# A change to a kernel

A Trainium2 kernel in raw Bass. Each change is traced through the code before it is run; then its result is given, and at the end why.

## The inputs

From the reference program:

~~~python
kernel_name = 'mk_gps_d1_gnn_r32_d4ed6f'
~~~

The reference program's inputs, by name, type and shape:

~~~text
x: float32 [3125, 256]
src: int32 [50000]
dst: int32 [50000]
L0_gnn_Wq: float32 [256, 256]
L0_gnn_bq: float32 [256]
L0_gnn_Wk: float32 [256, 256]
L0_gnn_bk: float32 [256]
L0_gnn_Wv: float32 [256, 256]
L0_gnn_bv: float32 [256]
L0_gnn_Wskip: float32 [256, 256]
L0_gnn_bskip: float32 [256]
L0_gnn_gamma: float32 [256]
L0_gnn_beta: float32 [256]
L0_mix_Wq: float32 [4, 256, 256]
L0_mix_Wk: float32 [4, 256, 256]
L0_mix_Wv: float32 [4, 256, 256]
L0_mix_Wo: float32 [4, 256, 256]
L0_mix_bo: float32 [4, 256]
L0_mix_ln1_g: float32 [4, 256]
L0_mix_ln1_b: float32 [4, 256]
L0_mix_W1: float32 [4, 256, 1024]
L0_mix_b1: float32 [4, 1024]
L0_mix_W2: float32 [4, 1024, 256]
L0_mix_b2: float32 [4, 256]
L0_mix_ln2_g: float32 [4, 256]
L0_mix_ln2_b: float32 [4, 256]
L0_ffn_attention_mask: float32 [8, 1, 1, 128]
L0_ffn_wr: float32 [256, 1]
L0_ffn_br: float32 [1]
L0_ffn_w1: float32 [256, 1024]
L0_ffn_b1: float32 [1024]
L0_ffn_w2: float32 [1024, 256]
L0_ffn_b2: float32 [256]
~~~

## The kernel

This version passes the check below. Parts that the changes do not touch are left out, as marked.

~~~python
import concourse.bass as bass
from concourse import mybir
from contextlib import ExitStack
F32 = mybir.dt.float32
I32 = mybir.dt.int32
ALU = mybir.AluOpType
ACT = mybir.ActivationFunctionType
AX = mybir.AxisListType
N, E, HID, HEADS, LAYERS, FF = 3125, 50000, 256, 8, 4, 1024
DH = HID // HEADS
P = 125
NT = N // P
G = 5
NG = NT // G
C = HID // 128
KC = FF // 128
EPP = E // P
T = 5
NB = EPP // T
VW = DH + 1
AW = HEADS * VW
TW = AW + HEADS
W7 = T + 2
KVW = HID + AW
NO_RUN = E
BIG = 1e30
EPS = 1e-5
GNN_SCALE = float(DH) ** -0.5
MIX_SCALE = float(DH) ** -0.25
CONSTS = 4 + 4
KEPT = max(1, int(0.5 * N)) - 1
RSQRT_SEED = float(0x5F3759DF)
class Order:
    def __init__(self, engine, sem):
        self.engine, self.sem, self.base, self.n = engine, sem, 0, 0
    def mark(self, instruction):
        self.n += 1
        instruction.then_inc(self.sem, 1)
        return self.n
    def need(self, n):
        self.engine.wait_ge(self.sem, self.base + n)
    def link(self, instruction):
        self.need(self.mark(instruction))
def gps_kernel(nc, A, out):
    ctx = ExitStack()
    with ctx:
        def sb(name, shape, dt=F32):
            return ctx.enter_context(nc.sbuf_tensor(name, shape, dt))
        def sem(name):
            return ctx.enter_context(nc.semaphore(name))
        def dram(name, shape):
            return nc.dram_tensor(name, shape, F32, kind="Internal").ap()
        kv_tab = dram("kv_tab", [N, KVW])
        q_tab = dram("q_tab", [N, HID])
        log = dram("log", [E + 2, TW])
        dst_tab = dram("dst_tab", [P, EPP])
        skip_d = dram("skip_d", [N, HID])
        xn_d = dram("xn_d", [N, HID])
        w_d = dram("w_d", [NT, P])
        xm = sb("xm", [P, NT, HID])
        qe = sb("qe", [P, NT, HID])
        kst = sb("kst", [P, NT, HID])
        vst = sb("vst", [P, NT, AW])
        vmix = vst[:, :, :].rearrange("p n (c f) -> p n c f", c=C)
        vgnn = vst[:, :, :].rearrange("p n (h f) -> p n h f", h=HEADS)
        KV = sb("KV", [P, 2, T, KVW])
        QWB = sb("QWB", [P, N])
        ring = QWB[:, 0:G * HID].rearrange("p (j f) -> p j f", j=G)
        Q = QWB[:, 0:2 * T * HID].rearrange("p (k t f) -> p k t f", k=2, t=T)
        S = sb("S", [P, 2, T, TW])
# ... lines 71 to 90 left out
        xh = sb("xh", [P, G, HID])
# ... lines 92 to 115 left out
        ident = sb("ident", [128, 128])
# ... lines 117 to 123 left out
        rstd = sb("rstd", [P, NT])
        nmr = sb("nmr", [P, NT])
# ... lines 126 to 129 left out
        kmx_b = sb("kmx_b", [P, HID])
        iota_row, lower = kmx[:, 0:P], kmx[:, P:2 * P]
# ... lines 132 to 136 left out
        BD = sb("BD", [128, C, 128])
        BDT = sb("BDT", [128, C, 128])
        dg = BDT
        hd = sb("hd", [P, TW])
        carried = hd[:, 0:AW]
        keys = sb("keys", [P, 4, HEADS])
        K2, V2 = w_o[0:HEADS, 0, 0:2 * P], w_o[0:HEADS, 1, 0:2 * P]
        F2, M2 = m_sb[0:HEADS, 0, 0:2 * P], m_sb[0:HEADS, 1, 0:2 * P]
        pen2 = BDT[0:HEADS, :, :].rearrange("h c n -> h (c n)")[:, 0:2 * P + 1]
        fac = sb("fac", [P, 2, HEADS])
        key_tile = sb("key_tile", [P, 2, NT])
        wcol = s40[:, 0:NT]
        wrow = kmx_b[0:NT, 0:P]
        cnt = BDT[0:P, :, :].rearrange("p c n -> p (c n)")[:, 0:3 * NT].rearrange("p (s n) -> p s n", s=3)
        kv_flat = KV[:, :, :, :].rearrange("p a t f -> p (a t f)")
        first_row = QWB[:, G * HID:G * HID + P]
        compared = kv_flat[:, 0:N].rearrange("p (n q) -> p n q", n=NT)
        dst_rows = kv_flat[:, 0:G * EPP].rearrange("p (j t) -> p j t", j=G)
        dst_junk = kv_flat[:, G * EPP:(G + 1) * EPP]
        fl = kv_flat[:, 0:G * TW].rearrange("p (j f) -> p j f", j=G)
        agg = QWB[:, 0:G * AW]
        mean = QWB[:, G * AW:G * AW + G * HID]
        dots = mean.rearrange("p (j f) -> p j f", j=G)
        junk = KV[:, :, :, :].rearrange("p a t f -> p (a t f)")[:, 0:N]
        bank = [ctx.enter_context(nc.psum_tensor(f"bank{i}", [128, 512], F32)) for i in range(8)]
        def psT(j):
            return bank[j % 2][:, 0:C * P].rearrange("p (c n) -> p c n", c=C)
        def psQ(j):
            return bank[2 + j % 2][0:P, 0:HID]
        def psKV(j):
            return bank[4 + j % 2][0:P, :]
        def psQK(j):
            return bank[2 + j % 2][0:P, :]
        def psVS(j):
            return bank[4 + j % 2][0:P, :]
        def psY(j):
            return bank[6 + j % 2][0:P, 0:HID]
        def psH(j, half):
            return bank[2 + 2 * (j % 2) + half][:, 0:4 * P].rearrange("p (k n) -> p k n", k=4)
        def psC(c):
            return bank[2 + c][:, 0:129]
        def psB(j):
            return bank[2 + j % 2][0:P, 0:AW]
        psX, psM = bank[7], bank[4]
# ... lines 181 to 185 left out
        xh_ready, pt_done, hT_ready = sem("xh_ready"), sem("transposed_plus_5"), sem("hT_ready_plus_2")
# ... lines 187 to 191 left out
        e_prep, e_gath, e_logits_used, e_used, e_logit, e_exp, e_state, e_scat, e_idx = (
            sem("edge_tables_ready"), [sem(f"gathered{k}") for k in range(2)],
            sem("queries_used_plus_2"), sem("keys_and_values_used_plus_2"),
            sem("logits_ready"), sem("weights_ready"), sem("sums_ready"), [sem(f"scattered{k}_plus_16") for k in range(2)],
            sem("indices_copied"))
# ... lines 197 to 205 left out
        h_done, hg_ok, y_done, y_free = sem("hidden_done"), sem("gelu_done_plus_1"), sem("ffn_done"), sem("ffn_read_plus_2")
        hd_in, hd_used = sem("first_runs_loaded"), sem("boundary_ready")
        b_t, b_k, b_m, b_f, b_d, b_e = sem("keys_transposed"), sem("keys_ready"), sem("maxima_found"), sem("maxima_transposed"), sem("factor_logits_ready"), sem("factors_ready")
        x_in, xn_in, skip_in = sem("x_reloaded"), sem("normalised_x_reloaded"), sem("skips_reloaded")
        f_run = [sem(f"runs_gathered{j}") for j in range(G)]
        f_used, oh_ok, oh_ps = sem("runs_summed_plus_5"), sem("onehots_ready"), sem("boundary_sums_plus_1")
        f_pre, f_gelu, f_xmx, x1_ok = sem("gnn_out_ready_plus_1"), sem("gnn_gelu_done"), sem("residuals_added"), sem("x1_normalised")
        y_norm, y_normed, x1_norm = sem("gnn_layer_norm_ready"), sem("gnn_rows_normalised"), sem("x1_layer_norm_ready")
        xx_ok = sem("x1_used")
        w_ok, w_t, w_row, w_st, w_b = sem("w_ready"), sem("w_transposed"), sem("w_row_ready"), sem("w_stored"), sem("w_spread")
        f_y, o_ok, o_st = sem("ffn_rows_ready"), sem("out_ready"), sem("out_stored")
        dve_order, act_order, pool_order = sem("dve_order"), sem("act_order"), sem("pool_order")
        x_v = A["x"].rearrange("(n p) f -> p n f", p=P)
        out_v = out.rearrange("(n p) f -> p n f", p=P)
        kv_v = kv_tab.rearrange("(n p) f -> p n f", p=P)
        q_v = q_tab.rearrange("(n p) f -> p n f", p=P)
        skip_v = skip_d.rearrange("(n p) f -> p n f", p=P)
        xn_v = xn_d.rearrange("(n p) f -> p n f", p=P)
        log_v = log[0:E, :].rearrange("(p t) f -> p t f", p=P)
        def row(v):
            return v.rearrange("(a n) -> a n", a=1)
        PER_LAYER = 3 * NT
        def w_a(L, i):
            return L * PER_LAYER + i + NT
        def w_c1(L, i):
            return L * PER_LAYER + i + 2 * NT
        def w_c2(L, i):
            return L * PER_LAYER + i + 3 * NT
        def w_f(i):
            return i + NT + LAYERS * PER_LAYER
        def settle(engine):
            engine.sem_inc(waited, 1)
        def groups(engine, body):
            with engine.Fori(0, NG - 1) as g:
                body(g, False)
            body(NG - 1, True)
        block = ctx.enter_context(nc.Block())
        @block.sync
        def _(sp):
            sp.dma_start(dst_i[:, :], A["dst"].rearrange("(p t) -> p t", p=P)).then_inc(s_dst, 16)
            for g in range(NG):
                sp.dma_start(xm[:, g * G:(g + 1) * G, :], x_v[:, g * G:(g + 1) * G, :]).then_inc(s_x[g], 16)
            for i, w in enumerate(("L0_gnn_Wq", "L0_gnn_Wk", "L0_gnn_Wv", "L0_gnn_Wskip")):
                sp.dma_start(w_big[:, :, i * HID:(i + 1) * HID], A[w].rearrange("(c k) n -> k c n", k=128)).then_inc(s_wg, 16)
            for i, b in enumerate(("L0_gnn_bq", "L0_gnn_bk", "L0_gnn_bv", "L0_gnn_bskip")):
                sp.dma_start(gnn_b[:, i * HID:(i + 1) * HID], row(A[b]).to_broadcast([P, HID])).then_inc(s_wg, 16)
            sp.dma_start(src_i[:, :], A["src"].rearrange("(p t) -> p t", p=P)).then_inc(s_idx, 16)
            sp.wait_ge(d_f, 1)
            sp.dma_start(dst_tab, dst_f[:, :]).then_inc(d_st, 16)
            for t, (g_, b_) in ((ln1, ("L0_mix_ln1_g", "L0_mix_ln1_b")), (ln2, ("L0_mix_ln2_g", "L0_mix_ln2_b"))):
                for i, v in enumerate((g_, b_)):
                    sp.dma_start(t[:, i, :, :], A[v].rearrange("l (c k) -> k l c", k=128), allow_slow_non_contiguous=True).then_inc(s_const, 16)
            sp.dma_start(b1_mix[:, :, :], A["L0_mix_b1"].rearrange("l (c k) -> k l c", k=128), allow_slow_non_contiguous=True).then_inc(s_const, 16)
            sp.dma_start(b1_ffn[:, :], A["L0_ffn_b1"].rearrange("(c k) -> k c", k=128), allow_slow_non_contiguous=True).then_inc(s_const, 16)
            sp.dma_start(b2_row[:, :], row(A["L0_ffn_b2"])).then_inc(s_const, 16)
            sp.dma_start(br_b[:, :], row(A["L0_ffn_br"]).to_broadcast([P, 1])).then_inc(s_const, 16)
            with sp.Fori(0, NG) as g:
                sp.wait_ge(gp_free, g * G + G + 2)
                settle(sp)
                sp.wait_ge(xh_copied, g * G + G + G)
                settle(sp)
                sp.dma_start(q_v[:, bass.ds(g * G, G), :], qe[:, bass.ds(g * G, G), :]).then_inc(gp_stored, 16)
                sp.dma_start(kv_v[:, bass.ds(g * G, G), 0:HID], kst[:, bass.ds(g * G, G), :]).then_inc(gp_stored, 16)
                sp.dma_start(kv_v[:, bass.ds(g * G, G), HID:KVW], vst[:, bass.ds(g * G, G), :]).then_inc(gp_stored, 16)
                sp.dma_start(xn_v[:, bass.ds(g * G, G), :], xm[:, bass.ds(g * G, G), :]).then_inc(gp_stored, 16)
                sp.dma_start(skip_v[:, bass.ds(g * G, G), :], ring[:, :, :]).then_inc(gp_stored, 16)
            with sp.Fori(0, LAYERS) as L:
                sp.wait_ge(ctx_done, L + 1)
                for i, w in enumerate(("L0_mix_Wq", "L0_mix_Wk", "L0_mix_Wv")):
                    sp.dma_start(w_qkv[:, :, i * HID:(i + 1) * HID], A[w][bass.ds(L, 1), :, :].rearrange("l (c k) n -> k (l c) n", k=128)).then_inc(s_wqkv, 16)
                sp.wait_ge(m_ok, L + 1)
                sp.dma_start(w_o[:, :, :], A["L0_mix_Wo"][bass.ds(L, 1), :, :].rearrange("l (c k) n -> k (l c) n", k=128)).then_inc(s_wo, 16)
                sp.dma_start(bo_b[:, :], A["L0_mix_bo"][bass.ds(L, 1), :].to_broadcast([DH, HID])).then_inc(s_wo, 16)
                sp.wait_ge(gp_done, NT)
                sp.wait_ge(y_free, L * NT + 2)
                sp.dma_start(w_big[:, :, :], A["L0_mix_W1"][bass.ds(L, 1), :, :].rearrange("l (c k) n -> k (l c) n", k=128)).then_inc(s_w1, 16)
                sp.dma_start(w_down[:, :, :], A["L0_mix_W2"][bass.ds(L, 1), :, :].rearrange("l (c k) n -> k (l c) n", k=128)).then_inc(s_w2, 16)
                sp.dma_start(b2_b[:, :], A["L0_mix_b2"][bass.ds(L, 1), :].to_broadcast([P, HID])).then_inc(s_w2, 16)
            sp.wait_ge(ctx_done, LAYERS + 1)
            for i, v in enumerate(("L0_gnn_gamma", "L0_gnn_beta")):
                sp.dma_start(vecs[:, i, :], row(A[v]).to_broadcast([P, HID])).then_inc(s_vec, 16)
            sp.dma_start(vecs[:, 2, :], A["L0_ffn_wr"].rearrange("n a -> a n").to_broadcast([P, HID])).then_inc(s_vec, 16)
            sp.dma_start(kst[:, :, :], xn_v).then_inc(xn_in, 16)
            sp.dma_start(vst[:, :, 0:HID], skip_v).then_inc(skip_in, 16)
            sp.wait_ge(at_free, LAYERS * NT + 2)
            sp.dma_start(qe[:, :, :], x_v).then_inc(x_in, 16)
            sp.wait_ge(y_free, LAYERS * NT + 2)
            sp.dma_start(w_big[:, :, :], A["L0_ffn_w1"].rearrange("(c k) n -> k c n", k=128)).then_inc(s_w1, 16)
            sp.dma_start(w_down[:, :, :], A["L0_ffn_w2"].rearrange("(c k) n -> k c n", k=128)).then_inc(s_w2, 16)
            sp.wait_ge(w_row, 1)
            sp.dma_start(w_d, wrow[:, :]).then_inc(w_st, 16)
            sp.wait_ge(w_st, 16)
            sp.dma_start(QWB[:, :], w_d.rearrange("n p -> (n p)").rearrange("(a f) -> a f", a=1).to_broadcast([P, N])).then_inc(w_b, 16)
            with sp.Fori(0, NG) as g:
                sp.wait_ge(o_ok, g + 1)
                sp.dma_start(out_v[:, bass.ds(g * G, G), :], vst[:, bass.ds(g * G, G), 0:HID]).then_inc(o_st, 16)
            sp.wait_ge(o_st, 16 * NG)
        @block.gpsimd
        def _(gp):
            order = Order(gp, pool_order)
            gp.memset(ident[:, :], 0.0).then_inc(gn, 1)
            gp.memset(ones[:, :], 1.0).then_inc(gn, 1)
            gp.memset(zeros[:, :], 0.0)
            gp.memset(hd[:, 0:AW], 0.0).then_inc(gn, 1)
            gp.memset(hd[:, AW:TW], -BIG).then_inc(gn, 1)
            gp.wait_ge(gn, 4)
            gp.iota(iota_tile[:, :], pattern=[[P, NT]], base=0, channel_multiplier=0, allow_small_or_imprecise_dtypes=True).then_inc(gn, 1)
            gp.iota(part_base[:, :], pattern=[[0, 1]], base=0, channel_multiplier=EPP, allow_small_or_imprecise_dtypes=True).then_inc(gn, 1)
            gp.iota(node[:, :], pattern=[[P, NT]], base=0, channel_multiplier=1, allow_small_or_imprecise_dtypes=True).then_inc(gn, 1)
            gp.affine_select(out=ident[:, :], in_=ident[:, :], compare_op=ALU.not_equal, fill=1.0, base=0,
                             pattern=[[-1, 128]], channel_multiplier=1).then_inc(gn, 1)
            def gather(b, k, between=None):
# ... lines 318 to 321 left out
                for t in range(T):
                    gp.indirect_dma_start(out=Q[:, k, t, :], out_offset=None, in_=q_tab,
                                          in_offset=bass.IndirectOffsetOnAxis(ap=idx[:, k, 1, t:t + 1], axis=0)).then_inc(e_gath[k], 16)
                if between:
                    between()
                gp.wait_ge(e_used, b + 1)
                settle(gp)
                for t in range(T):
                    gp.indirect_dma_start(out=KV[:, k, t, :], out_offset=None, in_=kv_tab,
                                          in_offset=bass.IndirectOffsetOnAxis(ap=idx[:, k, 0, t:t + 1], axis=0)).then_inc(e_gath[k], 16)
            def store(b, k):
                gp.wait_ge(e_state, b + 1)
                settle(gp)
                gp.dma_start(log_v[:, bass.ds(b * T, T), :], S[:, k, :, :]).then_inc(e_scat[k], 16)
# ... lines 336 to 355 left out
            PER = 2 * 2
            start = order.n
            def turn(r, more=True, between=None):
                order.base, order.n = start + r * PER, 0
                for k in range(2):
                    if more:
                        gather(2 * r + 2 + k, k, between if k == 0 else None)
                    store(2 * r + k, k)
            def bias(L, g):
                gp.wait_ge(xh_ready, w_c2(L, g * G + G - 1) + 1)
                settle(gp)
                for j in range(G):
                    ins = gp.tensor_tensor(xm[:, g * G + j, :], xm[:, g * G + j, :], b2_b[:, :], ALU.add)
                ins.then_inc(b2_ok, 1)
            def layer(L, more):
# ... lines 371 to 376 left out
                with gp.Fori(0, NG) as g:
                    for j in range(G):
                        i = g * G + j
                        gp.wait_ge(pt_done, w_c1(L, i) + 1)
                        settle(gp)
                        gp.tensor_tensor(xh[:, j, :].rearrange("p (h d) -> p h d", d=DH), qe[:, i, :].rearrange("p (h d) -> p h d", d=DH),
                                         qsum[:, bass.ds(i * HEADS, HEADS)].unsqueeze(2).to_broadcast([P, HEADS, DH]), ALU.mult).then_inc(xh_ready, 1)
                gp.wait_ge(s_w2, L * 32 + 32)
                settle(gp)
# ... lines 386 to 395 left out
                gp.wait_ge(e_scat[k], 16 + 16 * (NB // 2))
            gp.wait_ge(e_state, NB)
            gp.indirect_dma_start(out=hd[:, :], out_offset=None, in_=log,
                                  in_offset=bass.IndirectOffsetOnAxis(ap=end_i[:, NT:NT + 1], axis=0)).then_inc(hd_in, 16)
            gp.wait_ge(s_vec, 3 * 16)
            gp.wait_ge(y_free, LAYERS * NT + 2)
            gp.iota(iota_row[:, :], pattern=[[1, P]], base=0, channel_multiplier=0, allow_small_or_imprecise_dtypes=True).then_inc(gn, 1)
            gp.affine_select(out=lower[:, :], in_=ones[0:P, 0:P], compare_op=ALU.is_gt, fill=0.0, base=0,
                             pattern=[[-1, P]], channel_multiplier=1).then_inc(gn, 1)
            gp.wait_ge(x_in, 16)
            base = order.n
            with gp.Fori(0, NG) as g:
                order.base, order.n = base + g * 2, 0
                for j in range(G):
                    gp.wait_ge(f_used, g * G + j + 1)
                settle(gp)
                order.link(gp.tensor_copy(part_ring[:, :], end_i[:, bass.ds(g * G, G)]))
                settle(gp)
                for j in range(G):
                    gp.indirect_dma_start(out=fl[:, j, :], out_offset=None, in_=log,
                                          in_offset=bass.IndirectOffsetOnAxis(ap=part_ring[:, j:j + 1], axis=0)).then_inc(f_run[j], 16)
                rows = qe[:, bass.ds(g * G, G), :]
                order.link(gp.tensor_tensor(rows, rows, xm[:, bass.ds(g * G, G), :], ALU.add))
                settle(gp)
                gp.tensor_tensor(rows, rows, vecs[:, 1:2, :].to_broadcast([P, G, HID]), ALU.add).then_inc(f_xmx, 1)
                assert order.n == 2
        @block.vector
        def _(v):
            order = Order(v, dve_order)
            link, mark, need = order.link, order.mark, order.need
            total = [0]
            def enter(register, per):
                order.base, order.n = total[0] + register * per, 0
            def leave(turns, per):
                assert order.n == per, (order.n, per)
                total[0] += turns * per
                order.base, order.n = 0, total[0]
            def straight():
                total[0] = order.n
            def inv_std(n0, n):
                a, y, t = nr_v[:, 0:n], nr_i[:, 0:n].bitcast(F32), nr_t[:, 0:n]
                link(nc.vector.tensor_scalar(a, mv[:, bass.ds(n0, n), 1], EPS, None, ALU.add))
                link(nc.vector.tensor_scalar(nr_i[:, 0:n], nr_v[:, 0:n].bitcast(I32), -0.5, RSQRT_SEED, ALU.mult, ALU.add))
                for step in range(3):
                    link(nc.vector.tensor_tensor(t, y, y, ALU.mult))
                    link(nc.vector.tensor_tensor(t, t, a, ALU.mult))
                    link(nc.vector.tensor_scalar(t, t, -0.5, 1.5, ALU.mult, ALU.add))
                    link(nc.vector.tensor_tensor(rstd[:, bass.ds(n0, n)] if step == 2 else y, y, t, ALU.mult))
                link(nc.vector.scalar_tensor_tensor(out=nmr[:, bass.ds(n0, n)], in0=mv[:, bass.ds(n0, n), 0], scalar=-1.0,
                                                    in1=rstd[:, bass.ds(n0, n)], op0=ALU.mult, op1=ALU.mult))
            INV = 15
# ... lines 447 to 493 left out
            def aggregate(g):
                settle(v)
                for j in range(G):
                    n = mark(nc.vector.bn_aggr(mvs[:, j, :], bst[:, j, :]))
                need(n)
                settle(v)
                link(nc.vector.tensor_copy(mv[:, bass.ds(g * G, G), :], mvs[:, :, :]))
            def stats(g):
                for j in range(G):
                    n = mark(nc.vector.bn_stats(bst[:, j, :], xm[:, g * G + j, :]))
                need(n)
                aggregate(g)
# ... lines 506 to 512 left out
            def rows_of_x(i, j):
                v.wait_ge(pt_done, i + 1)
                v.wait_ge(xh_copied, i + 1)
                nc.vector.tensor_scalar(xh[:, j, :], xm[:, i, :], mv[:, i, 0:1], rstd[:, bass.ds(i, 1)],
                                        ALU.subtract, ALU.mult).then_inc(xh_ready, 1)
            for j in range(G):
                rows_of_x(j, j)
# ... lines 520 to 549 left out
            v.sem_inc(d_ok, 1)
            v.wait_ge(xh_ready, NT)
            mark(nc.vector.memset(mv[:, :, 0], 0.0))
            link(nc.vector.tensor_tensor(mv[:, :, 1], mv[:, :, 1], rstd[:, :], ALU.mult))
            link(nc.vector.tensor_tensor(mv[:, :, 1], mv[:, :, 1], rstd[:, :], ALU.mult))
            straight()
            def seven(t):
                return t.rearrange("p (h w) -> p h w", h=HEADS)
            def edge_logits(b, turn, k):
                prev = 1 - k
                v.wait_ge(e_gath[k], turn * (2 * T * 16) + 2 * T * 16)
                link(nc.vector.tensor_copy(sm[:, k, :], same[:, bass.ds(b * T, T)]))
                mark(nc.vector.tensor_scalar(seven(P7[:, 0:HEADS * W7])[:, :, 1:1 + T],
                                                   sm[:, k, :].unsqueeze(1).to_broadcast([P, HEADS, T]),
                                                   -1.0, BIG, ALU.add, ALU.mult))
                mark(nc.vector.tensor_copy(seven(L7[:, k, :])[:, :, 0], seven(M7[:, prev, :])[:, :, T]))
                link(nc.vector.tensor_tensor(Q[:, k, :, :], Q[:, k, :, :], KV[:, k, :, 0:HID], ALU.mult))
                link(nc.vector.tensor_reduce(out=seven(L7[:, k, :])[:, :, 1:1 + T].rearrange("p h t -> p t h"),
                                             in_=Q[:, k, :, :].rearrange("p t (h d) -> p t h d", d=DH), axis=AX.X, op=ALU.add))
                v.sem_inc(e_logits_used, 1)
                link(nc.vector.tensor_tensor_scan(F7[:, :], P7[:, 0:HEADS * W7], L7[:, k, :], initial=-BIG, op0=ALU.add, op1=ALU.max))
                link(nc.vector.tensor_tensor_scan(M7[:, k, ::-1], P7[:, 1:HEADS * W7 + 1][:, ::-1], F7[:, ::-1], initial=-BIG,
                                                  op0=ALU.add, op1=ALU.max))
                nc.vector.tensor_tensor(E7[:, k, :], L7[:, k, :], M7[:, k, :], ALU.subtract).then_inc(e_logit, 1)
            def edge_sums(b, turn, k):
                prev = 1 - k
                v.wait_ge(e_scat[k], turn * 16 + 16)
                v.wait_ge(e_exp, b + 1)
                w = seven(E7[:, k, :])
# ... lines 579 to 591 left out
            EDGE = 10 + T
            def edge_steps(turn):
                b = 2 * turn
                edge_logits(b, turn, 0)
                yield
                edge_sums(b, turn, 0)
                edge_logits(b + 1, turn, 1)
                yield
                edge_sums(b + 1, turn, 1)
                yield
            v.wait_ge(gp_stored, 5 * 16 * NG + 1)
            nc.vector.memset(vmix[:, :, :, 128:129], 1.0).then_inc(mix_start, 1)
            def residual(L, g, done, free, prepare=None):
                for j in range(G + 1):
                    i = g * G + j
                    if j < G:
                        v.wait_ge(done, L * NT + i + 1)
                        nc.vector.tensor_tensor(xm[:, i, :], psY(j), xm[:, i, :], ALU.add).then_inc(free, 1)
                        if prepare:
                            prepare(j)
# ... lines 612 to 631 left out
            LA = 2 * G + 2 * EDGE
            assert NB == LAYERS * 2 * NG * 2
            with v.Fori(0, LAYERS) as L:
                LAYER = (INV + 1) + NG * LA + 4 + (NG + 1) + 12 + NG * (1 + 2 * G) + INV + NG * (1 + 2 * G + 2 * EDGE)
                lbase = total[0] + L * LAYER
                used = [0]
                def part(register, per):
                    order.base, order.n = lbase + used[0] + register * per, 0
                def end_part(turns, per):
                    assert order.n == per, (order.n, per)
                    used[0] += turns * per
# ... lines 643 to 698 left out
                PER = 1 + 2 * G
# ... lines 700 to 707 left out
                PER = 1 + 2 * G + 2 * EDGE
# ... lines 709 to 713 left out
                    def logits(j):
                        if j in (1, 3):
                            edge_logits(2 * turn + j // 2, turn, j // 2)
# ... lines 717 to 764 left out
            with v.Fori(0, NG) as g:
# ... lines 766 to 784 left out
                link(nc.vector.tensor_tensor(mean.rearrange("p (x d) -> p x d", d=DH), heads(agg)[:, :, 0:DH],
                                             s40[:, :].unsqueeze(2).to_broadcast([P, G * HEADS, DH]), ALU.mult))
                nc.vector.tensor_tensor(rows_of(vst, g), rows_of(vst, g), mean.rearrange("p (j f) -> p j f", j=G), ALU.add).then_inc(f_pre, 1)
            leave(NG, per_group)
            v.wait_ge(xn_in, 16)
            def group_stats(g):
                settle(v)
                for j in range(G):
                    n = mark(nc.vector.bn_stats(bst[:, j, :], vst[:, g * G + j, 0:HID]))
                need(n)
                aggregate(g)
            per_group = 2 + 2 * G
            with v.Fori(0, NG) as g:
                enter(g, per_group)
                v.wait_ge(f_gelu, g + 1)
                settle(v)
                link(nc.vector.tensor_tensor(rows_of(vst, g), rows_of(vst, g), rows_of(kst, g), ALU.add))
                group_stats(g)
            leave(NG, per_group)
            inv_std(0, NT)
            v.sem_inc(y_norm, 1)
            straight()
            per_group = 3 + 2 * G
            with v.Fori(0, NG) as g:
                enter(g, per_group)
                v.wait_ge(y_normed, g * G + G)
                settle(v)
                link(nc.vector.tensor_tensor(rows_of(vst, g), rows_of(vst, g), vecs[:, 0:1, :].to_broadcast([P, G, HID]), ALU.mult))
                v.wait_ge(f_xmx, g + 1)
                settle(v)
                link(nc.vector.tensor_tensor(rows_of(vst, g), rows_of(vst, g), rows_of(qe, g), ALU.add))
                group_stats(g)
            leave(NG, per_group)
            inv_std(0, NT)
            v.sem_inc(x1_norm, 1)
            straight()
            per_group = G + 1
            with v.Fori(0, NG) as g:
                enter(g, per_group)
                v.wait_ge(x1_ok, g * G + G)
                settle(v)
                for j in range(G):
                    i = g * G + j
                    mark(nc.vector.scalar_tensor_tensor(out=dots[:, j, :], in0=kst[:, i, :], scalar=1.0, in1=vecs[:, 2, :],
                                                        op0=ALU.mult, op1=ALU.mult, accum_out=wcol[:, bass.ds(i, 1)]))
                link(nc.vector.tensor_tensor(rows_of(qe, g), rows_of(vst, g), rows_of(kst, g), ALU.add))
            leave(NG, per_group)
            v.sem_inc(xx_ok, 1)
            link(nc.vector.tensor_scalar(wcol[:, :], wcol[:, :], br_b[:, 0:1], None, ALU.add))
            v.sem_inc(w_ok, 1)
            v.wait_ge(w_t, 1)
            link(nc.vector.tensor_copy(wrow[:, :], psX[0:NT, 0:P]))
            v.sem_inc(w_row, 1)
            v.wait_ge(w_b, 16)
            link(nc.vector.memset(cnt[:, :, :], 0.0))
            for n in range(NT):
                w = wcol[:, n:n + 1]
                if n:
                    link(nc.vector.tensor_scalar(junk[:, 0:n * P], QWB[:, 0:n * P], w, 0.0, ALU.is_ge, ALU.add, accum_out=cnt[:, 0, n:n + 1]))
                link(nc.vector.tensor_scalar(junk[:, n * P:N], QWB[:, n * P:N], w, 0.0, ALU.is_gt, ALU.add, accum_out=cnt[:, 1, n:n + 1]))
                link(nc.vector.scalar_tensor_tensor(out=junk[:, n * P:(n + 1) * P], in0=QWB[:, n * P:(n + 1) * P], scalar=w, in1=lower[:, :],
                                                    op0=ALU.is_equal, op1=ALU.mult, accum_out=cnt[:, 2, n:n + 1]))
            link(nc.vector.tensor_tensor(cnt[:, 0, :], cnt[:, 0, :], cnt[:, 1, :], ALU.add))
            link(nc.vector.tensor_tensor(cnt[:, 0, :], cnt[:, 0, :], cnt[:, 2, :], ALU.add))
            link(nc.vector.scalar_tensor_tensor(out=wcol[:, :], in0=cnt[:, 0, :], scalar=float(KEPT) - 0.5, in1=wcol[:, :],
                                                op0=ALU.is_lt, op1=ALU.mult))
            with v.Fori(0, NG) as g:
                for j in range(G):
                    i = g * G + j
                    v.wait_ge(f_y, i + 3)
                    ins = nc.vector.scalar_tensor_tensor(out=vst[:, i, 0:HID], in0=vst[:, i, 0:HID], scalar=wcol[:, bass.ds(i, 1)],
                                                         in1=qe[:, i, :], op0=ALU.mult, op1=ALU.add)
                ins.then_inc(o_ok, 1)
        @block.scalar
        def _(act):
            order = Order(act, act_order)
            def turned(w, j, gain, shift):
                act.wait_ge(pt_done, w + 1 + G)
                if gain is None:
                    nc.scalar.activation(hT[:, j % 3, :, :], psT(j), ACT.Copy).then_inc(hT_ready, 1)
                else:
                    nc.scalar.activation(hT[:, j % 3, 0, :], psT(j)[:, 0, :], ACT.Identity, scale=gain[0], bias=shift[0])
                    nc.scalar.activation(hT[:, j % 3, 1, :], psT(j)[:, 1, :], ACT.Identity, scale=gain[1], bias=shift[1]).then_inc(hT_ready, 1)
            def normalised(w, i, j):
                act.wait_ge(pt_done, w + 1)
                settle(act)
                nc.scalar.activation(xh[:, j, :], xm[:, i, :], ACT.Identity, scale=rstd[:, bass.ds(i, 1)],
                                     bias=nmr[:, bass.ds(i, 1)]).then_inc(xh_ready, 1)
            def hidden(h0, i, j, function, bias):
                for half in range(2):
                    act.wait_ge(h_done, h0 + i * 2 + half + 1)
                    for k in range(4):
                        ins = nc.scalar.activation(hg[:, j % 2, 4 * half + k, :], psH(j, half)[:, k, :], function,
                                                   bias=bias[:, 4 * half + k:4 * half + k + 1])
                    ins.then_inc(hg_ok, 1)
            with act.Fori(0, NG) as g:
                for j in range(G):
                    i = g * G + j
                    act.wait_ge(xh_ready, i + 1)
                    nc.scalar.activation(xm[:, i, :], xh[:, j, :], ACT.Copy).then_inc(xh_copied, 1)
                    turned(i, j, None, None)
            def edge_weights(turn, k):
                act.wait_ge(e_logit, 2 * turn + k + 1)
                nc.scalar.activation(E7[:, k, :], E7[:, k, :], ACT.Exp, scale=GNN_SCALE).then_inc(e_exp, 1)
            act.wait_ge(s_const, 16 * CONSTS)
            act.wait_ge(mix_start, 1)
            with act.Fori(0, LAYERS) as L:
# ... lines 892 to 904 left out
                def projections(g, last):
                    for j in range(G):
# ... lines 907 to 910 left out
                        nc.scalar.activation(kst[:, i, :], psKV(j)[:, 0:HID], ACT.Copy)
                        nc.scalar.activation(vmix[:, i, :, 0:128], psKV(j)[:, HID:2 * HID].rearrange("p (c f) -> p c f", c=C), ACT.Copy).then_inc(qk_act, 1)
                        if not last:
                            normalised(w_a(L, i + G), i + G, j)
                        act.wait_ge(qsub, L * NT + i + 3)
                        nc.scalar.activation(qe[:, i, :], qe[:, i, :], ACT.Exp, scale=MIX_SCALE).then_inc(qexp, 1)
                        if j in (0, 2):
                            edge_weights(L * (2 * NG) + g, j // 2)
                groups(act, projections)
                with act.Fori(0, NG) as g:
                    for j in range(G):
                        act.wait_ge(kd, L * NT + g * G + j + 1)
                        nc.scalar.activation(ek[:, j, :], ek[:, j, :], ACT.Exp, scale=MIX_SCALE).then_inc(ek_ok, 1)
                with act.Fori(0, NG) as g:
                    for j in range(G):
# ... lines 926 to 931 left out
                def ffn(g, last):
                    for j in range(G):
                        i = g * G + j
                        if j + 1 < G or not last:
                            turned(w_c2(L, i + 1), (j + 1) % G, gain2, shift2)
                        hidden(L * (2 * NT), i, j, ACT.Gelu, cur_b1)
                        if not last:
                            normalised(w_c2(L, i + G), i + G, j)
                    for k in range(2):
                        edge_weights(L * (2 * NG) + NG + g, k)
                groups(act, ffn)
            act.wait_ge(b_d, 1)
            nc.scalar.activation(fac[:, :, :], fac[:, :, :], ACT.Exp, scale=GNN_SCALE).then_inc(b_e, 1)
            with act.Fori(0, NG) as g:
                act.wait_ge(f_pre, g + 2)
                settle(act)
                nc.scalar.activation(vst[:, bass.ds(g * G, G), 0:HID], vst[:, bass.ds(g * G, G), 0:HID], ACT.Gelu).then_inc(f_gelu, 1)
            for ready, out_rows, done in ((y_norm, vst, y_normed), (x1_norm, kst, x1_ok)):
                act.wait_ge(ready, 1)
                with act.Fori(0, NT) as i:
                    nc.scalar.activation(out_rows[:, i, 0:HID], vst[:, i, 0:HID], ACT.Identity, scale=rstd[:, bass.ds(i, 1)],
                                         bias=nmr[:, bass.ds(i, 1)]).then_inc(done, 1)
            act.wait_ge(x1_ok, NT)
            def copied(i, j):
                act.wait_ge(pt_done, w_f(i) + 1)
                nc.scalar.activation(xh[:, j, :], kst[:, i, :], ACT.Copy).then_inc(xh_ready, 1)
            for j in range(G):
                copied(j, j)
            turned(w_f(0), 0, None, None)
            def routed_ffn(g, last):
                for j in range(G):
                    i = g * G + j
                    if j + 1 < G or not last:
                        turned(w_f(i + 1), (j + 1) % G, None, None)
                    hidden(LAYERS * 2 * NT, i, j, ACT.Gelu_apprx_tanh, b1_ffn)
                    if not last:
                        copied(i + G, j)
                    if j:
                        ffn_rows(i - 1, j - 1)
                ffn_rows(g * G + G - 1, G - 1)
            def ffn_rows(i, j):
                act.wait_ge(xx_ok, 1)
                act.wait_ge(y_done, i + 1 + LAYERS * NT)
                nc.scalar.activation(vst[:, i, 0:HID], psY(j), ACT.Copy).then_inc(f_y, 1)
            groups(act, routed_ffn)
        @block.tensor
        def _(pe):
            mm = nc.tensor.matmul
            def room(sem, n, j):
                pe.wait_ge(sem, n + 1 + (j == 0))
            def turn(w, j):
                pe.wait_ge(xh_ready, w + 1)
                room(hT_ready, w, j)
                for c in range(C):
                    ins = nc.tensor.transpose(psT(j)[:, c, :], xh[:, j, c * 128:(c + 1) * 128], ident[0:P, 0:P])
                ins.then_inc(pt_done, 1)
            def ffn_up(i, j):
                for half in range(2):
                    for k in range(4):
                        for c in range(C):
                            ins = mm(psH(j, half)[:, k, :], w_big[:, c, (4 * half + k) * 128:(4 * half + k + 1) * 128], hT[:, j % 3, c, :],
                                     start=(c == 0), stop=(c == C - 1))
                    ins.then_inc(h_done, 1)
            def ffn_down(free, y0, h0, i, j, bias):
                room(free, y0 + i, j)
                if bias:
                    mm(psY(j), ones[0:1, 0:P], b2_row[0:1, :], start=True, stop=False)
                for half in range(2):
                    pe.wait_ge(hg_ok, h0 + i * 2 + half + 2)
                    for k in range(4 * half, 4 * half + 4):
                        ins = mm(psY(j), hg[:, j % 2, k, :], w_down[:, k, :], start=(k == 0 and not bias), stop=(k == KC - 1))
                ins.then_inc(y_done, 1)
            def ffn(w, free, y0, h0, bias):
                turn(w(0), 0)
                def up(i, j):
                    pe.wait_ge(hT_ready, w(i) + 3)
                    ffn_up(i, j)
                def group(g, last):
                    turn(w(g * G + 1), 1)
                    up(g * G, 0)
                    for j in range(G):
                        i = g * G + j
                        if j + 2 < G or (j + 2 == G and not last):
                            turn(w(i + 2), (j + 2) % G)
                        if j + 1 < G:
                            up(i + 1, j + 1)
                        ffn_down(free, y0, h0, i, j, bias)
                groups(pe, group)
            pe.wait_ge(gn, 8)
            pe.wait_ge(d_f, 1)
            mm(psX[0:P, 0:P], ends[:, 0:1].to_broadcast([P, P]), ident[0:P, 0:P], start=True, stop=True).then_inc(d_b, 1)
            pe.wait_ge(s_wg, 8 * 16)
            turn(0, 0)
            def gnn_group(g, last):
                for j in range(G):
                    i = g * G + j
                    if j + 1 < G or not last:
                        turn(i + 1, (j + 1) % G)
                    pe.wait_ge(hT_ready, i + 3)
                    room(gp_free, i, j)
                    for half, ps in enumerate((psQK(j), psVS(j))):
                        for c in range(C):
                            ins = mm(ps, hT[:, j % 3, c, :], w_big[:, c, half * 512:(half + 1) * 512], start=(c == 0), stop=(c == C - 1))
                    ins.then_inc(gp_done, 1)
            groups(pe, gnn_group)
            with pe.Fori(0, LAYERS) as L:
# ... lines 1038 to 1058 left out
                pe.wait_ge(km_dg, L + 1)
                mm(psX[0:P, 256:512], ones[:, 0:P], dg[:, :, :].rearrange("p c n -> p (c n)"), start=True, stop=True).then_inc(km_b, 1)
                for c in range(C):
                    mm(psC(c), zeros[:, 0:128], zeros[:, :], start=True, stop=False)
# ... lines 1063 to 1084 left out
                def attention(g, last):
                    for j in range(G):
                        i = g * G + j
                        if j + 1 < G or not last:
                            turn(w_c1(L, i + 1), (j + 1) % G)
                        pe.wait_ge(hT_ready, w_c1(L, i) + 3)
                        room(at_free, L * NT + i, j)
                        for c in range(C):
                            ins = mm(psY(j), hT[:, j % 3, c, :], m_sb[:, c, :], start=(c == 0), stop=(c == C - 1))
                        ins.then_inc(at_done, 1)
# ... lines 1095 to 1106 left out
            ins.then_inc(b_f, 1)
            pe.wait_ge(hd_used, 1)
            with pe.Fori(0, NG) as g:
                for j in range(G):
                    i = g * G + j
                    pe.wait_ge(oh_ok, i + 1)
                    pe.wait_ge(f_used, i + 4 + (j == 0))
                    mm(psB(j), onehots[:, j, 0, :], hd[:, 0:AW], start=True, stop=False)
                    mm(psB(j), onehots[:, j, 1, :], S[:, 1, T - 1, 0:AW], start=False, stop=True).then_inc(oh_ps, 1)
            pe.wait_ge(w_ok, 1)
            nc.tensor.transpose(psX[0:NT, 0:P], wcol[:, :], ident[0:P, 0:P]).then_inc(w_t, 1)
            pe.wait_ge(w_row, 1)
            pe.wait_ge(s_const, 16 * CONSTS)
            pe.wait_ge(s_w1, LAYERS * 16 + 16)
            pe.wait_ge(s_w2, LAYERS * 32 + 16)
            ffn(w_f, f_y, 0, LAYERS * 2 * NT, True)
INS = ["x", "src", "dst", "L0_gnn_Wq", "L0_gnn_bq", "L0_gnn_Wk", "L0_gnn_bk", "L0_gnn_Wv", "L0_gnn_bv", "L0_gnn_Wskip", "L0_gnn_bskip",
       "L0_gnn_gamma", "L0_gnn_beta", "L0_mix_Wq", "L0_mix_Wk", "L0_mix_Wv", "L0_mix_Wo", "L0_mix_bo", "L0_mix_ln1_g", "L0_mix_ln1_b",
       "L0_mix_W1", "L0_mix_b1", "L0_mix_W2", "L0_mix_b2", "L0_mix_ln2_g", "L0_mix_ln2_b", "L0_ffn_wr", "L0_ffn_br", "L0_ffn_w1",
       "L0_ffn_b1", "L0_ffn_w2", "L0_ffn_b2"]
def kernel(**inputs):
# ... lines 1128 to 1132 left out
    for name in INS:
        a = np.ascontiguousarray(inputs[name])
        arrays["in_" + name] = a
        aps[name] = nc.dram_tensor("in_" + name, a.shape, mybir.dt.from_np(a.dtype), kind="ExternalInput").ap()
    out = nc.dram_tensor("out", [N, HID], F32, kind="ExternalOutput").ap()
# ... lines 1138 to 1141 left out
~~~

## The check

Each version is built for the chip and then run in the instruction-level simulator with its race detector on. The run must end, and the outputs must be finite and agree with the reference within bounds. A version can fail by a data race, a semaphore race, a deadlock, NaN or inf, wrong values, a read of memory that it has not written, or a refusal by the build. The simulator fills memory that was never written with NaN and refuses most reads of bytes that still belong to an earlier tile. The race detector takes semaphore waits and drains, with what follows from them, as order. Queue order serves between TensorE's matmuls and transposes, except in the row-tile case below; on another engine it does not order a compute instruction's write after an earlier compute instruction's read, whatever the distance. It also counts as data races, when nothing orders them, two engines on one PSUM bank and 32-partition quadrant, reads included; two matmuls from different row tiles of one tiling mode into one bank and quadrant; and two Pool instructions in which different Q7 cores both read or both write the same 16 partitions, the cores being counted from each operand's start partition. A wait on an engine's compute instruction covers its earlier compute instructions. Most reads of SBUF or PSUM bytes last written under another tensor's name are refused, padding included.

## Change 1, to the kernel above

~~~diff
--- before.py
+++ after.py
@@ -402,10 +402,9 @@
             gp.iota(iota_row[:, :], pattern=[[1, P]], base=0, channel_multiplier=0, allow_small_or_imprecise_dtypes=True).then_inc(gn, 1)
             gp.affine_select(out=lower[:, :], in_=ones[0:P, 0:P], compare_op=ALU.is_gt, fill=0.0, base=0,
                              pattern=[[-1, P]], channel_multiplier=1).then_inc(gn, 1)
-            gp.wait_ge(x_in, 16)
             base = order.n
             with gp.Fori(0, NG) as g:
-                order.base, order.n = base + g * 2, 0
+                order.base, order.n = base + g, 0
                 for j in range(G):
                     gp.wait_ge(f_used, g * G + j + 1)
                 settle(gp)
@@ -414,11 +413,14 @@
                 for j in range(G):
                     gp.indirect_dma_start(out=fl[:, j, :], out_offset=None, in_=log,
                                           in_offset=bass.IndirectOffsetOnAxis(ap=part_ring[:, j:j + 1], axis=0)).then_inc(f_run[j], 16)
+            gp.wait_ge(x_in, 16)
+            gp.wait_ge(y_free, LAYERS * NT + 2)
+            with gp.Fori(0, NG) as g:
+                order.base, order.n = base + NG + g, 0
                 rows = qe[:, bass.ds(g * G, G), :]
                 order.link(gp.tensor_tensor(rows, rows, xm[:, bass.ds(g * G, G), :], ALU.add))
                 settle(gp)
                 gp.tensor_tensor(rows, rows, vecs[:, 1:2, :].to_broadcast([P, G, HID]), ALU.add).then_inc(f_xmx, 1)
-                assert order.n == 2
         @block.vector
         def _(v):
             order = Order(v, dve_order)
@@ -557,12 +559,12 @@
                 return t.rearrange("p (h w) -> p h w", h=HEADS)
             def edge_logits(b, turn, k):
                 prev = 1 - k
-                v.wait_ge(e_gath[k], turn * (2 * T * 16) + 2 * T * 16)
                 link(nc.vector.tensor_copy(sm[:, k, :], same[:, bass.ds(b * T, T)]))
                 mark(nc.vector.tensor_scalar(seven(P7[:, 0:HEADS * W7])[:, :, 1:1 + T],
                                                    sm[:, k, :].unsqueeze(1).to_broadcast([P, HEADS, T]),
                                                    -1.0, BIG, ALU.add, ALU.mult))
                 mark(nc.vector.tensor_copy(seven(L7[:, k, :])[:, :, 0], seven(M7[:, prev, :])[:, :, T]))
+                v.wait_ge(e_gath[k], turn * (2 * T * 16) + 2 * T * 16)
                 link(nc.vector.tensor_tensor(Q[:, k, :, :], Q[:, k, :, :], KV[:, k, :, 0:HID], ALU.mult))
                 link(nc.vector.tensor_reduce(out=seven(L7[:, k, :])[:, :, 1:1 + T].rearrange("p h t -> p t h"),
                                              in_=Q[:, k, :, :].rearrange("p t (h d) -> p t h d", d=DH), axis=AX.X, op=ALU.add))
@@ -804,9 +806,8 @@
             inv_std(0, NT)
             v.sem_inc(y_norm, 1)
             straight()
-            per_group = 3 + 2 * G
-            with v.Fori(0, NG) as g:
-                enter(g, per_group)
+            per_group = 3 + 2 * G + INV
+            def x1_group(g):
                 v.wait_ge(y_normed, g * G + G)
                 settle(v)
                 link(nc.vector.tensor_tensor(rows_of(vst, g), rows_of(vst, g), vecs[:, 0:1, :].to_broadcast([P, G, HID]), ALU.mult))
@@ -814,13 +815,9 @@
                 settle(v)
                 link(nc.vector.tensor_tensor(rows_of(vst, g), rows_of(vst, g), rows_of(qe, g), ALU.add))
                 group_stats(g)
-            leave(NG, per_group)
-            inv_std(0, NT)
-            v.sem_inc(x1_norm, 1)
-            straight()
-            per_group = G + 1
-            with v.Fori(0, NG) as g:
-                enter(g, per_group)
+                inv_std(g * G, G)
+                v.sem_inc(x1_norm, 1)
+            def weights_group(g):
                 v.wait_ge(x1_ok, g * G + G)
                 settle(v)
                 for j in range(G):
@@ -828,8 +825,18 @@
                     mark(nc.vector.scalar_tensor_tensor(out=dots[:, j, :], in0=kst[:, i, :], scalar=1.0, in1=vecs[:, 2, :],
                                                         op0=ALU.mult, op1=ALU.mult, accum_out=wcol[:, bass.ds(i, 1)]))
                 link(nc.vector.tensor_tensor(rows_of(qe, g), rows_of(vst, g), rows_of(kst, g), ALU.add))
-            leave(NG, per_group)
-            v.sem_inc(xx_ok, 1)
+                v.sem_inc(xx_ok, 1)
+            enter(0, per_group)
+            x1_group(0)
+            leave(1, per_group)
+            with v.Fori(0, NG - 1) as g:
+                enter(g, per_group + G + 1)
+                x1_group(g + 1)
+                weights_group(g)
+            leave(NG - 1, per_group + G + 1)
+            enter(0, G + 1)
+            weights_group(NG - 1)
+            leave(1, G + 1)
             link(nc.vector.tensor_scalar(wcol[:, :], wcol[:, :], br_b[:, 0:1], None, ALU.add))
             v.sem_inc(w_ok, 1)
             v.wait_ge(w_t, 1)
@@ -946,18 +953,26 @@
                 act.wait_ge(f_pre, g + 2)
                 settle(act)
                 nc.scalar.activation(vst[:, bass.ds(g * G, G), 0:HID], vst[:, bass.ds(g * G, G), 0:HID], ACT.Gelu).then_inc(f_gelu, 1)
-            for ready, out_rows, done in ((y_norm, vst, y_normed), (x1_norm, kst, x1_ok)):
-                act.wait_ge(ready, 1)
-                with act.Fori(0, NT) as i:
-                    nc.scalar.activation(out_rows[:, i, 0:HID], vst[:, i, 0:HID], ACT.Identity, scale=rstd[:, bass.ds(i, 1)],
+            act.wait_ge(y_norm, 1)
+            with act.Fori(0, NT) as i:
+                nc.scalar.activation(vst[:, i, 0:HID], vst[:, i, 0:HID], ACT.Identity, scale=rstd[:, bass.ds(i, 1)],
+                                     bias=nmr[:, bass.ds(i, 1)]).then_inc(y_normed, 1)
+            def normalised_x1(g, i, j):
+                act.wait_ge(x1_norm, g + 1)
+                act.wait_ge(pt_done, w_f(i) + 1)
+                settle(act)
+                for rows, done in ((xh[:, j, :], xh_ready), (kst[:, i, :], x1_ok)):
+                    nc.scalar.activation(rows, vst[:, i, 0:HID], ACT.Identity, scale=rstd[:, bass.ds(i, 1)],
                                          bias=nmr[:, bass.ds(i, 1)]).then_inc(done, 1)
-            act.wait_ge(x1_ok, NT)
-            def copied(i, j):
-                act.wait_ge(pt_done, w_f(i) + 1)
-                nc.scalar.activation(xh[:, j, :], kst[:, i, :], ACT.Copy).then_inc(xh_ready, 1)
             for j in range(G):
-                copied(j, j)
+                normalised_x1(0, j, j)
             turned(w_f(0), 0, None, None)
+            def ffn_rows(g, j):
+                i = g * G + j
+                act.wait_ge(xx_ok, g + 1)
+                act.wait_ge(y_done, i + 1 + LAYERS * NT)
+                settle(act)
+                nc.scalar.activation(vst[:, i, 0:HID], psY(j), ACT.Copy).then_inc(f_y, 1)
             def routed_ffn(g, last):
                 for j in range(G):
                     i = g * G + j
@@ -965,14 +980,10 @@
                         turned(w_f(i + 1), (j + 1) % G, None, None)
                     hidden(LAYERS * 2 * NT, i, j, ACT.Gelu_apprx_tanh, b1_ffn)
                     if not last:
-                        copied(i + G, j)
+                        normalised_x1(g + 1, i + G, j)
                     if j:
-                        ffn_rows(i - 1, j - 1)
-                ffn_rows(g * G + G - 1, G - 1)
-            def ffn_rows(i, j):
-                act.wait_ge(xx_ok, 1)
-                act.wait_ge(y_done, i + 1 + LAYERS * NT)
-                nc.scalar.activation(vst[:, i, 0:HID], psY(j), ACT.Copy).then_inc(f_y, 1)
+                        ffn_rows(g, j - 1)
+                ffn_rows(g, G - 1)
             groups(act, routed_ffn)
         @block.tensor
         def _(pe):
~~~

### Trace

**Step 1. The hunks, in order.**
- Pool, first hunk: `gp.wait_ge(x_in, 16)` leaves its place before the run gathers. The order stride goes from 2 to 1 per trip.
- Pool, second hunk: the loop is split. The `qe`/`xm`/`vecs` adds get their own `Fori` behind `x_in` and `y_free`. Touches `fl`, `part_ring`, `qe`, `pool_order`, `f_xmx`.
- Vector, `edge_logits`: the `e_gath[k]` wait moves below the writes of `sm`, `P7` and `L7` column 0.
- - Vector, x1 stage: `inv_std`, `x1_norm` and `xx_ok` become per group; the statistics and the dot products, already per group, now share a loop. Touches `mv`, `rstd`, `nmr`, `vst`, `kst`, `dots`, `wcol`, `qe`.
- ACT, normalisation: the x1 loop over NT and `copied` merge into `normalised_x1`, which writes `xh` and `kst`.
- ACT, `routed_ffn`: calls `normalised_x1(g + 1, i + G, j)`; `ffn_rows` waits `xx_ok >= g + 1`.
- PE: no line altered.

**Step 2. Pool counts.** NT = 25, G = 5, NG = 5. First loop: `order.base = base + g`, one `link`, so the waits are base+1, base+3 at g=2, base+5 at g=4. Second loop: `base + NG + g`, one `link`, so base+6 to base+10. These match the increments in order, and the removed assert of 2 no longer describes a trip.

**Step 3. Pool buffers.** Can the gathers into `fl` (part of `KV`) now land too early without `x_in`? `x_in` was tied only to `at_free`, on SP. `gp.wait_ge(y_free, LAYERS * NT + 2)` before the `iota` still precedes the gathers, as does `f_used`. The log is complete, since `gp.wait_ge(e_scat[k], 16 + 16 * (NB // 2))` stays in front. For `qe`, the `x_in` wait now sits directly before the adds; `xm` is covered by `y_free`. The second add reads `rows` after `order.link` on the first. No fault appears here.

**Step 4. The moved `e_gath` wait.** The three instructions now in front read `same`, `sm[k]` and `M7[prev]`, none written by a gather. Is `L7[:, k, :]` column 0 overwritten while the previous E7 subtraction still reads it? That subtraction increments `e_logit`, ACT's exp follows, and `edge_sums` waits `e_exp >= b + 1` before the next turn of the same k. `P7` was last read by scans that are linked, and `M7[prev]` was written under `link`. The multiply of `Q` and `KV` still comes after the wait. The reads of `sm` inside `edge_sums`, and the first setting of `M7` and `same`, are partly left out and are not guessed at.

**Step 5. Vector counts.** `x1_group`: one link, one link, then `group_stats` with 5 + 5 + 1, then `inv_std` with 2 + 12 + 1 = 15 = INV. The sum is 28 = 3 + 2*5 + 15. `weights_group`: 5 marks + 1 link = 6 = G + 1. The looped trip has 34, as `leave(NG - 1, per_group + G + 1)` asserts, and the tail has 6. All agree.

**Step 6. Does the per-group `inv_std` overwrite `rstd` or `nmr` while ACT reads them for the first normalisation?** `x1_group(g)` writes columns g*5 to g*5+4 after `v.wait_ge(y_normed, g * G + G)`, so ACT has finished those columns. Later ACT reads touch other columns. `x1_norm` rises after the link on `nmr`, which covers `rstd` and `vst`. Closed by the `y_normed` wait.

**Step 7. The x1 pipeline on ACT and Vector, first trips.** `x1_group(0)` ends with `x1_norm` = 1. ACT runs `normalised_x1(0, j, j)` for j = 0..4. It waits `pt_done >= w_f(j) + 1`, at most w_f(0) + 5. The name `transposed_plus_5` and w_f(0) earlier transposes make `pt_done` equal to w_f(0) + 5, so all five pass and `x1_ok` = 5.

Vector, loop trip g=0: `x1_group(1)` gives `x1_norm` = 2. `weights_group(0)` waits `x1_ok >= 5`, which passes, and `xx_ok` = 1. Loop trip g=1: `x1_group(2)` gives `x1_norm` = 3. `weights_group(1)` then waits `x1_ok >= 10`.

**Step 8. Who brings `x1_ok` from 5 to 10?** Only `normalised_x1(1, ...)`, called in `routed_ffn(0)` after `hidden(...)`. Before that ACT must pass `turned(w_f(0), 0, None, None)`, whose line is `act.wait_ge(pt_done, w + 1 + G)`, that is w_f(0) + 6. `pt_done` stands at w_f(0) + 5, so ACT needs one more PE transpose through `turn`.

**Step 9. When does PE issue that transpose?** It is `turn(w(0), 0)` at the head of `ffn(w_f, f_y, 0, LAYERS * 2 * NT, True)`. In front of it on the same queue stand `pe.wait_ge(w_ok, 1)`, the transpose of `wcol` (which increments `w_t`, not `pt_done`) and `pe.wait_ge(w_row, 1)`. The diff leaves these lines alone.

`w_ok` is incremented once, by Vector, at `v.sem_inc(w_ok, 1)` after the loop and after `weights_group(NG - 1)`, which itself waits `x1_ok >= 25`.

The cycle:
- Vector waits `x1_ok >= 10`, which needs ACT.
- ACT waits `pt_done >= w_f(0) + 6`, which needs PE.
- PE waits `w_ok >= 1`, which needs Vector past every `weights_group`.

Is there another source? `x1_ok` comes only from `normalised_x1`, and `pt_done` there only from `turn`. In the earlier form ACT normalised all NT rows before `turned(w_f(0))`, so `x1_ok` reached 25 without PE. The architecture page of the Trainium skill says that engines have their own instruction streams and meet only through semaphores, so nothing else releases any of the three.

**Step 10. Remaining places.** `normalised_x1` writes `kst` after `x1_norm`, and Vector's read of old `kst` was linked before that. `ffn_rows` overwrites `vst` after `xx_ok >= g + 1`, which follows the linked read of `vst`. `xx_ok` rises per group, in step with that wait. SP waits on `w_row` and stalls too.

**Step 11. Weighing.** The order counters and the buffer hazards visible in the printed lines are closed. The three-engine cycle of Step 9 is met on every schedule at trip g=1 of the Vector loop, whatever the timing. A race in the left-out `edge_sums` lines is only possible, not shown. The forecast is a run that stops with Vector, ACT and PE waiting on each other.

Verdict before the run: it deadlocks (chance of passing: 3 in 100).

### Result

The version deadlocked.

~~~text
DeadlockException: Deadlock detected!
simulate(): machine quiescent with 8 timeline(s) still parked — deadlock:
  Core 0: ACT waits for PE, PE waits for DVE, DVE waits for ACT.
  The program has branches, so an instruction said to be still to come may never run.
  Core 0: ACT is stuck at I-5012 (Activation, kernel.py:871): transposed_plus_5 (Sem117) is 330 and must be >= 331. PE I-6594 (Matmult, kernel.py:997) would add 1, but comes 5 instructions after I-6586, where PE is stuck; 9 more instructions would add to it.
  Core 0: PE is stuck at I-6586 (Matmult, kernel.py:1128): w_ready (Sem200) is 0 and must be >= 1. DVE I-3669 (EventSemaphore, just before kernel.py:843) would add 1, but comes 26 instructions after I-3578, where DVE is stuck.
  Core 0: DVE is stuck at I-3578 (EventSemaphore, just before kernel.py:825): x1_normalised (Sem195) is 5 and must be >= 10. ACT I-5068 (Activation, kernel.py:965) would add 1, but comes 24 instructions after I-5012, where ACT is stuck; 4 more instructions would add to it.
  Core 0: SP is stuck at I-176 (DMACopy, kernel.py:296): w_row_ready (Sem202) is 0 and must be >= 1. DVE I-3673 (EventSemaphore, just before kernel.py:846) would add 1, but comes 28 instructions after I-3578, where DVE is stuck.
  Core 0: PL is stuck at I-6996 (EventSemaphore): barrier_Pool_Activation_PE_DVE_SP_gather (Sem96) is 0 and must be >= 4. SP I-6993 (Drain) would add 1, but comes 10 instructions after I-176, where SP is stuck
~~~

## Trying a fix

Step 9 found it: ACT's `transposed_plus_5` 330 of 331, PE's `w_ready` 0 of 1 and DVE's `x1_normalised` 5 of 10 are its three waits. The routing-weight transpose must leave PE's path into `ffn`; behind it, bank 7 needs ACT's reads finished.

~~~diff
--- before.py
+++ after.py
@@ -1125,11 +1125,11 @@
                     mm(psB(j), onehots[:, j, 0, :], hd[:, 0:AW], start=True, stop=False)
                     mm(psB(j), onehots[:, j, 1, :], S[:, 1, T - 1, 0:AW], start=False, stop=True).then_inc(oh_ps, 1)
-            pe.wait_ge(w_ok, 1)
-            nc.tensor.transpose(psX[0:NT, 0:P], wcol[:, :], ident[0:P, 0:P]).then_inc(w_t, 1)
-            pe.wait_ge(w_row, 1)
             pe.wait_ge(s_const, 16 * CONSTS)
             pe.wait_ge(s_w1, LAYERS * 16 + 16)
             pe.wait_ge(s_w2, LAYERS * 32 + 16)
             ffn(w_f, f_y, 0, LAYERS * 2 * NT, True)
+            pe.wait_ge(w_ok, 1)
+            pe.wait_ge(f_y, NT + 2)
+            nc.tensor.transpose(psX[0:NT, 0:P], wcol[:, :], ident[0:P, 0:P]).then_inc(w_t, 1)
 INS = ["x", "src", "dst", "L0_gnn_Wq", "L0_gnn_bq", "L0_gnn_Wk", "L0_gnn_bk", "L0_gnn_Wv", "L0_gnn_bv", "L0_gnn_Wskip", "L0_gnn_bskip",
        "L0_gnn_gamma", "L0_gnn_beta", "L0_mix_Wq", "L0_mix_Wk", "L0_mix_Wv", "L0_mix_Wo", "L0_mix_bo", "L0_mix_ln1_g", "L0_mix_ln1_b",
~~~

PE enters `ffn` without `w_ok`, so ACT and Vector can advance group by group; none of their waits inside the FFN needs `w_t`. The new bank 7 hazard is closed by `f_y` at NT + 2, as Vector's `i + 3` implies a start of 2. Dropping `w_row` before `ffn` is covered by `xh_ready`, which follows `x1_norm`. The remaining risk is a race in the tail that the deadlock hid. Chance of passing: 85 in 100.

The patched version passed the check.

The run confirms that PE's early wait closed the cycle; the patched version was not run on a chip. The patch cures the fault. It gives up the overlap of the routing-weight spread and counting with the final FFN. The transpose could instead stand before PE's last group, behind an `f_y` wait for ACT's reads of bank 7 up to there, and with `w_row` awaited before bank 7 is reused; this was not run. That `f_y` starts at 2 rests on a left-out line. The `f_y` wait was not tested alone.

## Why change 1 failed

A wait may stand on a queue only if the increments that satisfy it do not depend on anything later on that same queue. A wait that is not met holds back what stands behind it on its queue, as the messages show for each stuck engine. The Trainium skill's page on debugging hangs lists an unsatisfiable set of semaphore waits as a cause, so a chip would hang too (not run).

In the passing kernel ACT normalised all NT rows before `turned(w_f(0), 0, None, None)`, so Vector could raise `w_ok` without a transpose from the final `ffn`.

The trace in hindsight. The trace's forecast was right, and Steps 7 to 9 decided it.

Step 3 is false where it says `x_in` "was tied only to `at_free`, on SP": that queue also passes `sp.wait_ge(ctx_done, LAYERS + 1)` earlier. The point does not touch the verdict.

Step 7 took `pt_done` = w_f(0) + 5 partly from the semaphore's name, with layer lines left out; the printed 330 settles it. Step 4 left `edge_sums` and the first setting of `M7` and `same` open; the patched version keeps the moved `e_gath` wait and passes the check.

To carry over. When a whole-stage handoff between engines becomes per group, list what each engine must still pass before each later group, including unchanged waits on a third engine that need the whole stage finished.
